# A change to a kernel

A Trainium2 kernel in raw Bass. Each change is traced through the code before it is run; then its result is given, and at the end why.

## The inputs

The reference program's inputs, by name, type and shape:

~~~text
x: float32 [2, 1024, 288]
cond_1152: float32 [2, 288]
L0_cond_P: float32 [288, 64]
L0_cond_W: float32 [2016, 288]
L0_cond_b: float32 [2016]
L1_cond_w_mod: float32 [288, 1728]
L1_cond_b_mod: float32 [1728]
L1_cond_w_qkv: float32 [288, 864]
L1_cond_b_qkv: float32 [864]
L1_cond_g_q: float32 [18]
L1_cond_g_k: float32 [18]
L1_cond_w_proj: float32 [288, 288]
L1_cond_b_proj: float32 [288]
L1_cond_w1: float32 [288, 1152]
L1_cond_b1: float32 [1152]
L1_cond_w2: float32 [1152, 288]
L1_cond_b2: float32 [288]
~~~

## The kernel

This version passes the check below. Parts that the changes do not touch are left out, as marked.

~~~python
from contextlib import ExitStack
import numpy as np
import concourse.bass as bass
from concourse import mybir
F32 = mybir.dt.float32
F16 = mybir.dt.float16
ALU = mybir.AluOpType
ACT = mybir.ActivationFunctionType
AX = mybir.AxisListType
B, T, H = 2, 1024, 288
D = 64
NH, HD = 16, 18
MLP = 4 * H
P128 = 128
TILES = T // P128
NT = B * TILES
KC = 96
NC = H // KC
HG = 4
GROUPS = B * NH // HG
GW = HG * HD
PARTS = 3
ROWS = 64
HP = HG // 2
PV_LAG = 2
EPS = 1e-6
SCORE_BOUND = 60.0
BLK = 8
LAG = 9
SQUARINGS = 8
TAYLOR = 6
ROUNDS = SQUARINGS + TAYLOR
FF = MLP // P128
CH = 256
REM = H - 2 * P128
BIAS = slice(PARTS * REM, PARTS * REM + 2)
REM_ROWS = BIAS.stop
W_SCALE = 64.0
# ... lines 39 to 62 stand in the diff
    at = [[] for _ in range(D + LAG)]
    first = 13
    for n in range(4 * NC):
        at[first + n].append(("angles", n))
    at[31].append(("lower", 0))
    at[33].append(("skew", 0))
    at[35].append(("term", 0))
    for n in range(TAYLOR):
        at[36 + 2 * n].append(("product", n))
        if n + 1 < TAYLOR - 1:
            at[37 + 2 * n].append(("term", n + 1))
    for n in range(TAYLOR, ROUNDS):
        at[48 + 3 * (n - TAYLOR)].append(("product", n))
    rest = [("z0", n) for n in range(NT // 2 * NC)] + [("mod", n) for n in range(4 * NC)]
# ... lines 77 to 82 left out
        while rest and sum(cost.get(kind, 1) for kind, _ in at[it]) < room:
# ... lines 84 to 88 left out
def build(nc, x, x_t, cond_t, P, P_t, W_fold, b_fold, w_mod, b_mod_cols, b_mod, w_qkv, b_qkv, g_q, g_k,
          w_proj, b_proj, w1, b1_cols, w2, b2, out):
    with ExitStack() as ctx:
        def sb(name, shape, dt=F32):
            return ctx.enter_context(nc.sbuf_tensor(name, shape, dt))
        def sem(name):
            return ctx.enter_context(nc.semaphore(name))
        ps = ctx.enter_context(nc.psum_tensor("ps", [P128, 8, 512], F32))
        ident = sb("ident", [P128, P128])
        ident16 = sb("ident16", [P128, P128], F16)
        neg_half = sb("neg_half", [P128, 1])
        x_sb = sb("x_sb", [P128, NT, H])
        o_tok = sb("o_tok", [P128, GROUPS, TILES, GW])
# ... lines 102 to 129 left out
        prob = arena1[:, :].rearrange("p (s q) -> p s q", s=8)
# ... lines 131 to 135 left out
        qk_op = arena2[:, 0:4096].bitcast(F16).rearrange("p (s a h t) -> p s a h t", s=2, a=2, h=HP)
        qk_split = arena2[:, 4096:6144].bitcast(F16).rearrange("p (t a h r) -> p t a h r", t=TILES, a=2, h=HG)
# ... lines 138 to 159 left out
        w1_sb = qk_mem[:, 0:3 * MLP].rearrange("p (c n) -> p c n", c=3)
        w2_sb = qk_mem[:, half_qk:half_qk + FF * H].rearrange("p (m n) -> p m n", m=FF)
        w1_h = arena2[:, 6144:7872].bitcast(F16).rearrange("p (c n) -> p c n", c=3)
        w1_l = arena2[:, 7872:9024].bitcast(F16).rearrange("p (c n) -> p c n", c=2)
# ... lines 164 to 167 left out
        v_op = sb("v_op", [P128, 2, TILES, HG, 32])
        o_acc = sb("o_acc", [P128, T])
        den_inv = sb("den_inv", [P128, TILES, HG])
        q_factor = sb("q_factor", [P128, 1])
# ... lines 172 to 246 left out
        w1_loaded, w2_loaded = sem("w1_loaded"), sem("w2_loaded")
# ... lines 248 to 259 left out
        lowT_psum, lowT_ready, skew_psum, skew_ready = sem("lowT_psum"), sem("lowT_ready"), sem("skew_psum"), sem("skew_ready")
        xp_ready, x_ready, k_psum, k_ready = sem("xp_ready"), sem("x_ready"), sem("k_psum"), sem("k_ready")
        z0_psum, z0_ready = sem("z0_psum"), sem("z0_ready")
        mod_psum, modrow_ready, modT_psum, modcol_ready = sem("mod_psum"), sem("modrow_ready"), sem("modT_psum"), sem("modcol_ready")
        wscaled, wqkv_split = sem("wscaled"), sem("wqkv_split")
        w_half, w_split, hh_ready, hl_ready, xh_ready, xsplit_ready = (
            sem("w_half"), sem("w_split"), sem("hh_ready"), sem("hl_ready"),
            sem("xh_ready"), sem("xsplit_ready"))
        gate_ready, wsum_ready, wscale, wcen_ready, rows_ready = (
            sem("gate_ready"), sem("wsum_ready"), sem("wscale"), sem("wcen_ready"), sem("rows_ready"))
        zslot_ready, xkept, qkv_psum, v_kept = sem("zslot_ready"), sem("xkept"), sem("qkv_psum"), sem("v_kept")
# ... lines 271 to 273 left out
        sq_ready, ssq_ready, kg_ready, hsd_ready, hrstd_ready, qkn_ready = (
            sem("sq_ready"), sem("ssq_ready"), sem("kg_ready"), sem("hsd_ready"), sem("hrstd_ready"), sem("qkn_ready"))
        split_h, split_ready = sem("split_h"), sem("split_ready")
        t_psum, op_ready, s_ready, exp_done, pv_done = sem("t_psum"), sem("op_ready"), sem("s_ready"), sem("exp_done"), sem("pv_done")
        vop_set, vop_ready, oacc_ready, oT_psum, den_ready, o_ready = (
            sem("vop_set"), sem("vop_ready"), sem("oacc_ready"), sem("oT_psum"), sem("den_ready"), sem("o_ready"))
        g_step, flag_ready, row_in, row_turned, row_ops_ready, row_q_ready = (
            sem("g_step"), sem("flag_ready"), sem("row_in"), sem("row_turned"), sem("row_ops_ready"), sem("row_q_ready"))
        row_s, row_max_ready, row_shift_ready, row_exp, row_pt_psum, row_pt_ready, row_o, row_rcp_ready, row_done = (
            sem("row_s"), sem("row_max_ready"), sem("row_shift_ready"), sem("row_exp"), sem("row_pt_psum"), sem("row_pt_ready"),
            sem("row_o"), sem("row_rcp_ready"), sem("row_done"))
# ... lines 285 to 298 left out
        def wait(eng, s, value):
            if not isinstance(value, int) or value > 0:
                eng.wait_ge(s, value)
        def pairs_of(body):
            half = CHUNKS // B
# ... lines 304 to 315 left out
        def where(eng, shifted, body):
            eng.wait_ge(flag_ready, 2)
            ok = eng.value_load(unshifted_ok[0:1, 0:1], min_val=0, max_val=1)
            with eng.If(ok < 1 if shifted else ok > 0):
                body()
        def where_shifted(eng, body):
            where(eng, True, body)
# ... lines 323 to 328 left out
        ROW_TILES = B * NH * TILES
        @block.sync
        def _(sp):
# ... lines 332 to 362 left out
            low = slice(REM, 2 * REM)
            sp.dma_start(wqkv_high[low, 2, :], wrem_low[low, :]).then_inc(rem_moved, 16)
            sp.dma_start(wqkv_high[BIAS.start + 1:BIAS.stop, 2, :], wrem_low[BIAS.start:BIAS.start + 1, :]).then_inc(rem_moved, 16)
            for r in range(2):
                sp.wait_ge(modrow_ready, r + 1)
                for b in range(B):
                    at = (64, 32)[r] + b
# ... lines 370 to 385 left out
        def _(pool):
# ... lines 387 to 503 left out
            def low_part(n, j):
                low = slice(2 * REM, 3 * REM)
# ... lines 506 to 542 left out
            def c_inputs(n, j, b):
                t = n - TILES * b
                wait(pool, oT2_psum, n - 1)
                pool.tensor_copy(o_row[:, j, :].rearrange("p (g f) -> p g f", g=4),
                                 o_tok[:, 4 * b:4 * b + 4, bass.ds(t, 1), :].rearrange("p g t f -> p g (t f)")).then_inc(orow_ready, 1)
                wait(pool, x2_ready, n - 1)
                pool.tensor_tensor(x_gb[:, j, :], x_sb[:, bass.ds(n, 1), :].rearrange("p t f -> p (t f)"),
                                   gate_bias[:, 0, b, :], ALU.add).then_inc(xgb_ready, 1)
            def c_low(n, j):
                low = slice(2 * REM, 3 * REM)
                pool.wait_ge(oT2_ready, n + 1)
                wait(pool, proj_ready, n - 1)
                for rows, cs in ((P128, slice(0, 2)), (PARTS * REM, slice(2, 3))):
                    pool.tensor_copy(oT2_h[0:rows, j, cs, :], oT2[0:rows, j, cs, :]).then_inc(ocast_ready, 1)
                pool.wait_ge(ocast_ready, 2 * n + 2)
                pool.tensor_tensor(oT2_l[:, j, :, :], oT2[:, j, 0:2, :], oT2_h[:, j, 0:2, :], ALU.subtract).then_inc(olow_step, 1)
                pool.wait_ge(olow_step, n + 1)
                pool.tensor_tensor(oT2_h[low, j, 2, :], oT2[low, j, 2, :], oT2_h[low, j, 2, :], ALU.subtract).then_inc(olow_ready, 1)
# ... lines 561 to 565 left out
                pool.tensor_tensor(rstd[:, j:j + 1], var_eps[:, j:j + 1], neg_half[:, 0:1], ALU.pow).then_inc(rstd2_ready, 1)
            def c_out_residual(c_no, n, j, b):
# ... lines 568 to 581 stand in the diff
                if b_next is not None:
                    for j in range(2):
# ... lines 584 to 593 left out
        def _(act):
# ... lines 595 to 657 left out
            def modulate(n, j, b):
                act.wait_ge(xT_psum, n + 1)
                wait(act, low_ready, n - 1)
                for c in range(3):
                    rows = P128 if c < 2 else PARTS * REM
                    ins = act.activation(xT[0:rows, j, c, :], ps[0:rows, 1, P128 * c:P128 * c + P128], ACT.Identity,
# ... lines 664 to 679 left out
            def step_a(n, j, batch):
# ... lines 681 to 683 left out
                wait(act, ssq_ready, n)
# ... lines 685 to 688 left out
                wait(act, hrstd_ready, n)
                act.activation(head_sd, head_ssq, ACT.Sqrt, bias=eps_head[:, :]).then_inc(hsd_ready, 1)
                act.wait_ge(qkv_psum, 3 * n + 3)
                t = n - TILES * batch[0]
                act.activation(v_all[:, 4 * batch[0]:4 * batch[0] + 4, bass.ds(t, 1), :, :].rearrange("p g t h d -> p g (t h d)"),
                               ps[:, 4 + 3 * j, 0:H].rearrange("p (g f) -> p g f", g=4), ACT.Copy, scale=1.0 / W_SCALE).then_inc(v_kept, 1)
                if batch[2] is not None:
# ... lines 696 to 715 stand in the diff
                               bias=row_shift, accum_out=row_den).then_inc(row_exp, 1)
            where_shifted(act, lambda: head_rows(act, lambda g, h, m: None, row_tile_act))
            def c_turn_o(n, j, first=False):
                banks = (C_FIRST_BANKS if first else C_BANKS)[j]
                act.wait_ge(oT2_psum, n + 1)
                wait(act, olow_ready, n - 1)
                for rows, cs in ((P128, slice(0, 2)), (PARTS * REM, slice(2, 3))):
                    ins = act.activation(oT2[0:rows, j, cs, :], ps[0:rows, banks[0], P128 * cs.start:P128 * cs.stop]
                                         .rearrange("p (c k) -> p c k", k=P128), ACT.Copy)
                ins.then_inc(oT2_ready, 1)
            def c_turn_x(n, j, b, first=False):
                banks = (C_FIRST_BANKS if first else C_BANKS)[j]
                act.wait_ge(xT2_psum, n + 1)
                for c in range(3):
                    rows = P128 if c < 2 else PARTS * REM
                    ins = act.activation(xn2T[0:rows, c, P128 * j:P128 * j + P128], ps[0:rows, banks[2], P128 * c:P128 * c + P128],
                                         ACT.Identity, scale=mod_cols[0:rows, 3, c, b:b + 1], bias=mod_cols[0:rows, 2, c, b:b + 1])
                ins.then_inc(xT2_ready, 1)
# ... lines 734 to 751 left out
        def _(pe):
# ... lines 753 to 780 left out
            def angles(n):
# ... lines 782 to 785 left out
                for g in range(4):
                    at = 512 * g + P128 * part
# ... lines 788 to 791 left out
            def head_z0(n):
# ... lines 793 to 798 left out
                for j in range(2):
                    at = P128 * (2 * q % TILES + j)
# ... lines 801 to 821 left out
            def expm_term(n, squaring):
                to, j = 3 + (n + 1) % 2, TAYLOR - n
# ... lines 824 to 836 left out
            def expm_product(n):
                to, j = 3 + (n + 1) % 2, TAYLOR - n
# ... lines 839 to 860 left out
            def modulation(n):
                r, half, c = n // (2 * NC), n // NC % 2, n % NC
# ... lines 863 to 912 left out
            def rotate(n, j, b):
                pe.wait_ge(zslot_ready, n + 1)
                wait(pe, xrot_ready, n)
                pe.matmul(ps[:, 0, 0:H], z_slot[halves(j), :], Y[halves(j), b, :], start=True, stop=True,
                          tile_position=(D * j, 0)).then_inc(rot_ready, 1)
            def turn(n):
                pe.wait_ge(xn_ready, n + 1)
                wait(pe, xT_ready, n)
                for c in range(2):
                    pe.transpose(ps[:, 1, P128 * c:P128 * c + P128], xn[:, P128 * c:P128 * c + P128], ident[:, :])
                for g in range(PARTS):
                    mm = pe.matmul(ps[REM * g:REM * g + REM, 1, 2 * P128:3 * P128], xn[:, 2 * P128:H], ident[:, :],
                                   start=True, stop=True, tile_position=(0, REM * g))
                mm.then_inc(xT_psum, 1)
            def qkv(n, j, a):
                to, cols = ps[:, 2 + 3 * j + a, 0:H], slice(H * a, H * a + H)
                for c in range(2):
# ... lines 930 to 944 stand in the diff
            turn(0)
            rotate(2, 0, 0)
# ... lines 947 to 949 left out
            def step_a(n, j, batch):
                pe.wait_ge(low_ready, n + 1)
                wait(pe, qkn_ready, 2 * n - 2)
                wait(pe, v_kept, n - 1)
# ... lines 954 to 956 left out
                    rotate(n + 3, 1 - j, batch[3])
                if batch[2] is not None:
# ... lines 959 to 1038 stand in the diff
                    for t in range(TILES):
                        mm = pe.transpose(ps[0:HD, 2 * a + t // 4, P128 * (t % 4):P128 * (t % 4) + P128], row_qk[:, a, t, :], ident[:, :])
                mm.then_inc(row_turned, 1)
            def row_tile_pe(g, h, t, n):
# ... lines 1043 to 1047 left out
                for kt in range(TILES):
                    mm = pe.transpose(ps[:, 6 + kt // 4, P128 * (kt % 4):P128 * (kt % 4) + P128], row_p[:, P128 * kt:P128 * kt + P128], ident[:, :])
                mm.then_inc(row_pt_psum, 1)
                pe.wait_ge(row_pt_ready, n + 1)
                for kt in range(TILES):
# ... lines 1053 to 1059 stand in the diff
                banks = (C_FIRST_BANKS if first else C_BANKS)[j]
                pe.wait_ge(orow_ready, n + 1)
                if not first:
                    wait(pe, oT2_ready, n)
                for c in range(2):
                    pe.transpose(ps[:, banks[0], P128 * c:P128 * c + P128], o_row[:, j, P128 * c:P128 * c + P128], ident[:, :])
                for g in range(PARTS):
                    mm = pe.matmul(ps[REM * g:REM * g + REM, banks[0], 2 * P128:3 * P128], o_row[:, j, 2 * P128:H], ident[:, :],
                                   start=True, stop=True, tile_position=(0, REM * g))
                mm.then_inc(oT2_psum, 1)
            def c_project(n, j, first=False):
                banks = (C_FIRST_BANKS if first else C_BANKS)[j]
                pe.wait_ge(olow_ready, n + 1)
                if not first:
                    wait(pe, xT2_ready, n - j)
                to = ps[:, banks[1], 0:H]
# ... lines 1076 to 1078 left out
                pe.matmul(to, oT2_h[0:PARTS * REM, j, 2, :], wp_h[0:PARTS * REM, 2, :], start=False, stop=True).then_inc(proj_ready, 1)
# ... lines 1080 to 1090 left out
            def c_up(c_no, n0, m):
# ... lines 1092 to 1094 left out
                to, cols = ps[:, 3 + m % 3, 0:CH], slice(P128 * m, P128 * m + P128)
                for c in range(2):
                    for i, (w, xs) in enumerate(((w1_h, xn2_h), (w1_h, xn2_l), (w1_l, xn2_h))):
                        pe.matmul(to, w[:, c, cols], xs[:, c, :], start=(c == i == 0), stop=False)
                pe.matmul(to, w1_h[0:PARTS * REM, 2, cols], xn2_h[0:PARTS * REM, 2, :], start=False, stop=True).then_inc(h_psum, 1)
            def c_down(c_no, j, ms):
                if ms.start == 0:
                    wait(pe, gated2_ready[j], c_no)
                tokens = slice(P128 * j, P128 * j + P128)
# ... lines 1104 to 1111 left out
            pe.wait_ge(wproj_split, 2)
            for step in (c_turn_o, c_project):
                for j in range(2):
                    step(j, j, True)
            for j in range(2):
                c_turn_x(j, j, True)
            pe.wait_ge(w_split, 6)
            def chunk_c(c_no, n0, b, b_next):
                for m in range(FF):
                    c_up(c_no, n0, m)
                    if b_next is not None:
                        if m == 0:
                            c_turn_o(n0 + 2, 0)
# ... lines 1125 to 1139 left out
        def _(dve):
# ... lines 1141 to 1164 left out
            def m_step(k):
# ... lines 1166 to 1168 left out
                at, r_at = k // BLK % 2, D + k // BLK
# ... lines 1170 to 1191 left out
            def modulation_columns():
                dve.wait_ge(modT_psum, 2)
                chunks = ((P128, slice(0, 2)), (PARTS * REM, slice(2, 3)))
                for s, (bank, row) in enumerate(((5, 0), (5, 32), (5, 96), (6, 0))):
                    for rows, cs in chunks:
                        src = ps[0:rows, bank, 0:3 * P128].rearrange("p (c q) -> p c q", c=3)[:, cs, row:row + B]
# ... lines 1198 to 1203 left out
            for it in range(D + LAG):
# ... lines 1205 to 1210 left out
                for kind, n in EXTRAS[it - 1] if it > 0 else ():
                    if kind == "modT" and n == 3:
# ... lines 1213 to 1216 left out
            dve.tensor_tensor_reduce(out=junk[:, :], in0=signs[:, :], in1=eye2[0:D, :], scale=-2.0, scalar=0.0,
                                     op0=ALU.mult, op1=ALU.add, accum_out=sign_of[:, :]).then_inc(sign_ready, 1)
            dve.wait_ge(diagrs_ready, D // BLK)
            dve.wait_ge(sign_ready, 1)
            dve.tensor_scalar(Winv[:, :], Z[0:D, D:2 * D], diag_rs[:, 0:1], sign_of[:, 0:1], ALU.mult, ALU.mult).then_inc(winv_ready, 1)
            def tile_of(n):
                return x_sb[:, bass.ds(n, 1), :].rearrange("p t f -> p (t f)")
# ... lines 1224 to 1230 stand in the diff
                    dve.wait_ge(split_h, 2 * g + 1 + a)
                    dve.tensor_tensor(part[low][:, :, a], src[:, :, a], part[0][:, :, a], ALU.subtract).then_inc(split_ready, 1)
                    dve.tensor_copy(part[high][:, :, a], part[0][:, :, a]).then_inc(split_ready, 1)
            def rotated(n, j, stats_of=None):
# ... lines 1235 to 1237 left out
                wait(dve, xkept, n - 1)
# ... lines 1239 to 1245 left out
            def normalise(n, j, stats_of=None):
                dve.wait_ge(rstd_ready, n + 1)
                wait(dve, xT_psum, n)
                if stats_of is not None:
                    dve.wait_ge(stats_ready, stats_of + 1)
                dve.tensor_scalar(xn[:, :], x_cur[:, j, :], mean_var[:, j, 0:1], rstd[:, j:j + 1], ALU.subtract, ALU.mult).then_inc(xn_ready, 1)
            def square_sums(n):
                dve.wait_ge(sq_ready, n + 1)
                dve.tensor_reduce(head_ssq, qk_sq.rearrange("p a (h d) -> p (a h) d", d=HD), AX.X, ALU.add).then_inc(ssq_ready, 1)
            def head_norms(n, t, j, b):
                dve.wait_ge(hsd_ready, n + 1)
                wait(dve, qkn_ready, 2 * n)
                dve.reciprocal(head_rstd, head_sd).then_inc(hrstd_ready, 1)
                dve.wait_ge(hrstd_ready, n + 1)
                for a, src in enumerate((ps[:, 2 + 3 * j, 0:H], ps[:, 3 + 3 * j, 0:H])):
                    dve.tensor_tensor(qkn[:, 4 * b:4 * b + 4, bass.ds(t, 1), a, :, :].rearrange("p g t h d -> p g (t h) d"),
                                      src.rearrange("p (g h d) -> p g h d", g=4, h=HG),
                                      head_rstd[:, 16 * a:16 * a + 16].rearrange("p (g h) -> p g h", g=4).unsqueeze(3)
                                      .broadcast_to([P128, 4, HG, HD]), ALU.mult).then_inc(qkn_ready, 1)
            dve.wait_ge(rows_ready, 2)
            dve.tensor_tensor(xn[:, :], g_row[:, :], g_row[:, :], ALU.mult).then_inc(g_step, 1)
# ... lines 1267 to 1269 left out
            bound = HD * SCORE_BOUND ** 2
            dve.tensor_scalar(unshifted_ok[:, :], var_eps[0:1, 0:1], bound, None, ALU.is_le).then_inc(flag_ready, 1)
# ... lines 1272 to 1282 stand in the diff
            mean_and_variance(1)
            rotated(2, 0)
# ... lines 1285 to 1287 left out
            def step_a(n, j, batch):
                after = batch[3] is not None
                if after:
                    rotated(n + 3, 1 - j)
                    dve.wait_ge(stats_ready, n + 4)
# ... lines 1293 to 1299 stand in the diff
                if after:
                    normalise(n + 3, 1 - j)
                if isinstance(n, int) and n == TILES:
# ... lines 1303 to 1330 stand in the diff
                dve.tensor_scalar(wp_h[0:PARTS * REM, 2, :], w_proj_sb[0:PARTS * REM, 2, :], W_SCALE, None, ALU.mult).then_inc(wproj_half, 1)
                dve.tensor_scalar(wp_h[:, 0:2, :], w_proj_sb[:, 0:2, :], W_SCALE, None, ALU.mult).then_inc(wproj_half, 1)
                dve.wait_ge(wproj_half, 2)
                dve.scalar_tensor_tensor(out=wp_h[low, 2, :], in0=w_proj_sb[low, 2, :], scalar=W_SCALE, in1=wp_h[low, 2, :],
                                         op0=ALU.mult, op1=ALU.subtract).then_inc(wproj_split, 1)
                dve.scalar_tensor_tensor(out=wp_l, in0=w_proj_sb[:, 0:2, :], scalar=W_SCALE, in1=wp_h[:, 0:2, :],
                                         op0=ALU.mult, op1=ALU.subtract).then_inc(wproj_split, 1)
                dve.wait_ge(w1_loaded, 16 * (1 + PARTS))
                dve.tensor_scalar(w1_h[0:PARTS * REM, 2, :], w1_sb[0:PARTS * REM, 2, :], W_SCALE, None, ALU.mult).then_inc(w_half, 1)
                dve.tensor_scalar(w1_h[:, 0:2, :], w1_sb[:, 0:2, :], W_SCALE, None, ALU.mult).then_inc(w_half, 1)
                dve.wait_ge(w_half, 2)
                dve.scalar_tensor_tensor(out=w1_h[low, 2, :], in0=w1_sb[low, 2, :], scalar=W_SCALE, in1=w1_h[low, 2, :],
                                         op0=ALU.mult, op1=ALU.subtract).then_inc(w_split, 1)
                for c in range(2):
                    dve.scalar_tensor_tensor(out=w1_l[:, c, :], in0=w1_sb[:, c, :], scalar=W_SCALE, in1=w1_h[:, c, :],
                                             op0=ALU.mult, op1=ALU.subtract).then_inc(w_split, 1)
                dve.wait_ge(w2_loaded, 16)
                dve.tensor_scalar(w2_h, w2_sb, W_SCALE, None, ALU.mult).then_inc(w_half, 1)
                dve.wait_ge(w_half, 3)
                for ms in (slice(0, 3), slice(3, 6), slice(6, 9)):
# ... lines 1351 to 1365 stand in the diff
                                    qkn[:, bass.ds(g, 1), :, a, bass.ds(h, 1), :].rearrange("p g t h d -> p (g t) h d")).then_inc(row_in, 1)
                dve.tensor_copy(row_v.unsqueeze(2), v_all[:, bass.ds(g, 1), :, bass.ds(h, 1), :].rearrange("p g t h d -> p (g t) h d")).then_inc(row_in, 1)
                dve.wait_ge(row_turned, m + 1)
                dve.tensor_copy(row_ops, ps[0:HD, 0:4, :].rearrange("p (a s) t -> p a (s t)", a=2)).then_inc(row_ops_ready, 1)
            def row_tile_dve(g, h, t, n):
                dve.wait_ge(row_ops_ready, HG * g + h + 1)
                dve.tensor_copy(row_q, row_ops[:, 0, :].rearrange("p (t q) -> p t q", q=P128)[:, bass.ds(t, 1), :].rearrange("p t q -> p (t q)")).then_inc(row_q_ready, 1)
# ... lines 1373 to 1375 left out
                dve.tensor_scalar(row_shift, row_max, -HD ** -0.5, None, ALU.mult).then_inc(row_shift_ready, 1)
# ... lines 1377 to 1379 left out
                dve.reciprocal(row_rcp, row_den).then_inc(row_rcp_ready, 1)
                dve.wait_ge(row_rcp_ready, n + 1)
                dve.wait_ge(row_o, n + 1)
                dve.tensor_scalar(o_tok[:, bass.ds(g, 1), bass.ds(t, 1), :].rearrange("p g t (h d) -> p (g t h) d", d=HD)[:, bass.ds(h, 1), :]
                                  .rearrange("p h d -> p (h d)"), ps[:, 0, 0:HD], row_rcp, None, ALU.mult).then_inc(row_done, 1)
            def row_attention():
                head_rows(dve, row_head_dve, row_tile_dve)
                split_weights()
            where_shifted(dve, row_attention)
            def c_gate(n, j, b, first=False):
                banks = (C_FIRST_BANKS if first else C_BANKS)[j]
                dve.wait_ge(proj_ready, n + 1)
                wait(dve, x2_ready, n)
                dve.scalar_tensor_tensor(out=gated, in0=ps[:, banks[1], 0:H], scalar=1.0 / W_SCALE, in1=gate[:, 0, b, :],
                                         op0=ALU.mult, op1=ALU.mult).then_inc(gated_ready, 1)
            def c_add(n, j, uses):
                dve.wait_ge(gated_ready, n + 1)
                dve.wait_ge(xgb_ready, n + 1)
                wait(dve, xgb2_ready[j], uses)
# ... lines 1399 to 1401 left out
            def c_mean_and_variance(n, j):
                dve.wait_ge(stats2_ready, n + 1)
                wait(dve, rstd2_ready, n - 1)
                dve.bn_aggr(mean_var[:, j, :], stats[:, j, :]).then_inc(mv2_ready, 1)
            def c_normalise(n, j):
                dve.wait_ge(rstd2_ready, n + 1)
                wait(dve, xT2_psum, n - 1)
                dve.tensor_scalar(xn_c[:, j, :], x_cur[:, j, :], mean_var[:, j, 0:1], rstd[:, j:j + 1], ALU.subtract, ALU.mult).then_inc(xn2_ready, 1)
            def split_x(n, j):
                dve.wait_ge(xT2_ready, n + 1)
                cols, low = slice(P128 * j, P128 * j + P128), slice(2 * REM, 3 * REM)
# ... lines 1413 to 1456 left out
    rows, cols = np.triu_indices(D, 1)
# ... lines 1458 to 1463 left out
def rows_of_128(vectors):
    full = vectors[:, :2 * P128].reshape(-1, 2, P128)
    rest = np.tile(vectors[:, 2 * P128:], (1, 4))[:, None, :]
# ... lines 1467 to 1503 left out
~~~

## The check

Each version is built for the chip and then run in the instruction-level simulator with its race detector on. The run must end, and the outputs must be finite and agree with the reference within bounds. A version can fail by a data race, a semaphore race, a deadlock, NaN or inf, wrong values, a read of memory that it has not written, or a refusal by the build. The simulator fills memory that was never written with NaN and refuses most reads of bytes that still belong to an earlier tile.

## Change 1, to the kernel above

~~~diff
--- before.py
+++ after.py
@@ -39,24 +39,11 @@
 CHUNKS = B * T // CH
 SH_MSA, SC_MSA, G_MSA, SH_MLP, SC_MLP, G_MLP = range(6)
 C_BANKS = ((0, 1, 2), (0, 2, 1))
-C_FIRST_BANKS = ((0, 1, 2), (6, 7, 3))
-T_AFTER = {7: 0, 9: 1}
-O_AFTER = 3
-def ring_units():
-    at, pairs = 0, []
-    for v in range(16):
-        units = [("S", 2 * v, at), ("S", 2 * v + 1, at + 1)]
-        at += 2
-        if v == O_AFTER:
-            units.append(("O", 0, at))
-            at += 1
-        if v in T_AFTER:
-            units.append(("T", T_AFTER[v], at))
-            at += 1
-        pairs.append(units)
-    return pairs, -(-at // 3) * 3
-RING_PAIRS, RING_LEN = ring_units()
-RING_AT = {p: (kind, n) for pair in RING_PAIRS for kind, n, p in pair}
+C_FIRST_BANKS = ((0, 1, 2), (4, 5, 3))
+SLOTS = 3
+PV, CHAIN = 6, 7
+O_PIECES = {1: 0, 3: 1}
+T_PIECES = {6: (0, 0), 7: (0, 1), 8: (1, 0), 9: (1, 1)}
 WEIGHT_SUMS = (24, 26, 28)
 WEIGHT_SCALES = (33, 34, 36, 38, 40, 42)
 def head_extras():
@@ -568,14 +555,14 @@
                 wait(pool, y_ready[j], c_no)
                 pool.tensor_tensor(x_gb2[:, j, :], x_cur[:, j, :],
                                    gate_bias[:, 1, b, :], ALU.add).then_inc(xgb2_ready[j], 1)
-            where(pool, False, lambda: pool.wait_ge(o_ready, GROUPS // 2))
+            where(pool, False, lambda: pool.wait_ge(o_ready, GROUPS))
             where_shifted(pool, lambda: pool.wait_ge(row_done, ROW_TILES))
-            pool.wait_ge(t_psum, HP * GROUPS)
+            pool.wait_ge(t_psum, 2 * HP * GROUPS)
             for j in range(2):
                 c_inputs(j, j, 0)
             for j in range(2):
                 c_low(j, j)
-            pool.wait_ge(o_ready, GROUPS)
+            pool.wait_ge(o_ready, 2 * GROUPS)
             for j in range(2):
                 c_rstd(j, j)
             def chunk_c(c_no, n0, b, b_next):
@@ -696,20 +683,15 @@
                     cast(n + 2, j)
             tiles_of(act, step_a)
             def exp_unit(g, u):
-                act.wait_ge(s_ready, 32 * g + u + 1)
+                n = 32 * g + u
+                slot = 2 * (n % SLOTS)
+                act.wait_ge(s_ready, n + 1)
                 wait(act, pv_done, 16 * g + u // 2 - 3)
-                act.activation(prob[:, u % 8, :], ps[:, 2 * slot_of(u):2 * slot_of(u) + 2, :].rearrange("p a q -> p (a q)"),
+                act.activation(prob[:, u % 8, :], ps[:, slot:slot + 2, :].rearrange("p a q -> p (a q)"),
                                ACT.Exp, scale=HD ** -0.5).then_inc(exp_done, 1)
-            def slot_of(u):
-                return next(p for pair in RING_PAIRS for kind, n, p in pair if (kind, n) == ("S", u)) % 3
-            def group_b(g):
+            for g in range(GROUPS):
                 for u in range(32):
                     exp_unit(g, u)
-            group_b(0)
-            with act.Fori(0, GROUPS // 2 - 1) as i:
-                group_b(2 * i + 1)
-                group_b(2 * i + 2)
-            group_b(GROUPS - 1)
             def row_tile_act(g, h, t, n):
                 act.wait_ge(row_shift_ready, n + 1)
                 act.activation(row_p, ps[:, 4:6, :].rearrange("p a q -> p (a q)"), ACT.Exp, scale=HD ** -0.5,
@@ -930,15 +912,12 @@
                     for i, (xs, w) in enumerate(((xT_h, wqkv_high), (xT_h, wqkv_low), (xT_l, wqkv_high))):
                         pe.matmul(to, xs[:, j, c, :], w[:, c, cols], start=(c == i == 0), stop=False)
                 pe.matmul(to, xT_h[0:REM_ROWS, j, 2, :], wqkv_high[0:REM_ROWS, 2, cols], start=False, stop=True).then_inc(qkv_psum, 1)
-            def bank(slot, a):
-                return ps[:, 2 * slot + a, :]
-            def turn_qk(g_next, h, slot):
+            def turn_qk(g_next, h, a, bank):
                 pe.wait_ge(split_ready, 4 * g_next + 4)
-                for a in range(2):
-                    to = bank(slot, a).bitcast(F16)
-                    for t in range(TILES):
-                        mm = pe.transpose(to[:, P128 * t:P128 * t + P128],
-                                          qk_split[:, t, a, 2 * h:2 * h + 2, :].rearrange("p e r -> p (e r)"), ident16[:, :])
+                to = ps[:, bank, :].bitcast(F16)
+                for t in range(TILES):
+                    mm = pe.transpose(to[:, P128 * t:P128 * t + P128],
+                                      qk_split[:, t, a, 2 * h:2 * h + 2, :].rearrange("p e r -> p (e r)"), ident16[:, :])
                 mm.then_inc(t_psum, 1)
             rotate(0, 0, 0)
             rotate(1, 1, 0)
@@ -959,80 +938,74 @@
                     turn(n + 2)
                 if isinstance(n, int) and n == NT - 1:
                     pe.wait_ge(vop_set, 3)
-                    turn_qk(0, 0, 0)
+                    for a in range(2):
+                        turn_qk(0, 0, a, a)
                 qkv(n, j, 2)
             tiles_of(pe, step_a)
-            def slot_free(g, p, before, after):
-                back = (p - 3) % RING_LEN
-                while back not in RING_AT or back < p and (
-                        RING_AT[back][0] == "O" and not before or RING_AT[back][0] == "T" and not after):
-                    back = (back - 3) % RING_LEN
-                kind, n = RING_AT[back]
-                of = g if back < p else g - 1
-                if kind == "S":
-                    wait(pe, exp_done, 32 * of + n + 1)
-                elif kind == "T":
-                    wait(pe, op_ready, HP * of + HP + n + 1)
-                else:
-                    wait(pe, o_ready, of)
-            def scores(g, u, par, slot):
-                kt, a, h = u // 4, u // 2 % 2, u % 2
+            def scores(g, u):
+                a, kt, h = u // 16, u // 2 % TILES, u % 2
+                n = 32 * g + u
+                if n == 2:
+                    pe.wait_ge(qkn_ready, 2 * NT)
+                    pe.wait_ge(v_kept, NT)
+                wait(pe, exp_done, n - SLOTS + 1)
                 if u < 2:
-                    pe.wait_ge(op_ready, HP * g + h + 1)
+                    pe.wait_ge(op_ready, 2 * HP * g + 2 * h + 2)
                 for e in range(2):
                     rows = slice(ROWS * e, ROWS * e + ROWS)
-                    mm = pe.matmul(bank(slot, e), qk_op[rows, 1 - par, 1, h, P128 * kt:P128 * kt + P128],
-                                   qk_op[rows, 1 - par, 0, h, 512 * a:512 * a + 512], start=True, stop=True,
+                    mm = pe.matmul(ps[:, 2 * (n % SLOTS) + e, :], qk_op[rows, 1 - g % 2, 1, h, P128 * kt:P128 * kt + P128],
+                                   qk_op[rows, 1 - g % 2, 0, h, 512 * a:512 * a + 512], start=True, stop=True,
                                    tile_position=(ROWS * e, 0))
                 mm.then_inc(s_ready, 1)
-            def weigh_v(g, w, par):
-                kt, a = w // 2, w % 2
+            def weigh_v(g, w):
+                a, kt = w // TILES, w % TILES
                 pe.wait_ge(exp_done, 32 * g + 2 * w + 2)
-                if w < 2:
-                    pe.wait_ge(vop_ready, g + 1)
-                    wait(pe, oacc_ready, 2 * g + a - 1)
+                if kt == 0:
+                    if a == 0:
+                        pe.wait_ge(vop_ready, g + 1)
+                    wait(pe, oacc_ready, 2 * g + a)
                 for h in range(HG):
-                    mm = pe.matmul(ps[32 * h:32 * h + 32, 6 + a, :], v_op[:, par, kt, h, :],
+                    mm = pe.matmul(ps[32 * h:32 * h + 32, PV, :], v_op[:, g % 2, kt, h, :],
                                    prob[:, (2 * w + h // 2) % 8, 512 * (h % 2):512 * (h % 2) + 512], start=(kt == 0), stop=(kt == TILES - 1),
                                    tile_position=(0, 32 * h))
                 mm.then_inc(pv_done, 1)
-            def turn_o(g, slot):
-                pe.wait_ge(oacc_ready, 2 * g + 2)
-                for t in range(TILES):
-                    mm = pe.transpose(bank(slot, t // 4)[:, P128 * (t % 4):P128 * (t % 4) + P128], o_acc[:, P128 * t:P128 * t + P128],
+            def turn_o(g, i):
+                pe.wait_ge(oacc_ready, 2 * g + 1 + i)
+                for t in range(4 * i, 4 * i + 4):
+                    mm = pe.transpose(ps[:, CHAIN, P128 * (t % 4):P128 * (t % 4) + P128], o_acc[:, P128 * t:P128 * t + P128],
                                       ident[:, :])
                 mm.then_inc(oT_psum, 1)
-            def group_b(g, par, before, after):
+            pe.wait_ge(qkn_ready, 2 * NT - 2)
+            for a in range(2):
+                turn_qk(0, 1, a, 2 + a)
+            for g in range(GROUPS):
                 for v in range(16):
-                    for kind, n, p in RING_PAIRS[v]:
-                        if kind == "S":
-                            slot_free(g, p, before, after)
-                            if not before and n == 2:
-                                pe.wait_ge(qkn_ready, 2 * NT)
-                                pe.wait_ge(v_kept, NT)
-                            scores(g, n, par, p % 3)
-                        elif kind == "T" and after:
-                            slot_free(g, p, before, after)
-                            turn_qk(g + 1, n, p % 3)
-                        elif kind == "O" and before:
-                            slot_free(g, p, before, after)
-                            turn_o(g - 1, p % 3)
-                        if kind == "S" and n % 2 == 1:
-                            if v >= PV_LAG:
-                                weigh_v(g, v - PV_LAG, par)
-                            elif before:
-                                weigh_v(g - 1, 16 - PV_LAG + v, 1 - par)
-            pe.wait_ge(qkn_ready, 2 * NT - 2)
-            turn_qk(0, 1, 1)
-            group_b(0, 0, False, True)
-            with pe.Fori(0, GROUPS // 2 - 1) as i:
-                group_b(2 * i + 1, 1, True, True)
-                group_b(2 * i + 2, 0, True, True)
-            group_b(GROUPS - 1, 1, True, False)
+                    scores(g, 2 * v)
+                    scores(g, 2 * v + 1)
+                    if v >= PV_LAG:
+                        weigh_v(g, v - PV_LAG)
+                    elif g > 0:
+                        weigh_v(g - 1, 16 - PV_LAG + v)
+                    if g > 0 and v in O_PIECES:
+                        i = O_PIECES[v]
+                        if i == 0:
+                            wait(pe, op_ready, 2 * HP * (g + 1))
+                        else:
+                            pe.wait_ge(o_ready, 2 * g - 1)
+                        turn_o(g - 1, i)
+                    if g + 1 < GROUPS and v in T_PIECES:
+                        h, a = T_PIECES[v]
+                        if h == a == 0:
+                            wait(pe, o_ready, 2 * g)
+                        else:
+                            pe.wait_ge(op_ready, 2 * HP * (g + 1) + 2 * h + a)
+                        turn_qk(g + 1, h, a, CHAIN)
             for w in range(16 - PV_LAG, 16):
-                weigh_v(GROUPS - 1, w, 1)
+                weigh_v(GROUPS - 1, w)
+            for i in range(2):
+                wait(pe, o_ready, 2 * GROUPS - 2 + i)
+                turn_o(GROUPS - 1, i)
             pe.wait_ge(exp_done, 32 * GROUPS)
-            turn_o(GROUPS - 1, 2)
             def row_head_pe(g, h, m):
                 pe.wait_ge(row_in, 3 * m + 3)
                 for a in range(2):
@@ -1053,7 +1026,7 @@
                     mm = pe.matmul(ps[:, 0, 0:HD], row_pT[:, P128 * kt:P128 * kt + P128], row_v[:, kt, :], start=(kt == 0), stop=(kt == TILES - 1))
                 mm.then_inc(row_o, 1)
             def row_attention():
-                pe.wait_ge(o_ready, GROUPS)
+                pe.wait_ge(o_ready, 2 * GROUPS)
                 head_rows(pe, row_head_pe, row_tile_pe)
             where_shifted(pe, row_attention)
             def c_turn_o(n, j, first=False):
@@ -1224,7 +1197,7 @@
             def split_qk(g):
                 src = qkn[:, bass.ds(g, 1), :, :, :, :].rearrange("p g t a h d -> p (g t) a h d")
                 part = [qk_split[:, :, :, :, HD * r:HD * r + HD] for r in range(PARTS)]
-                wait(dve, t_psum, HP * g)
+                wait(dve, t_psum, 2 * HP * g)
                 for a in range(2):
                     dve.tensor_copy(part[0][:, :, a], src[:, :, a]).then_inc(split_h, 1)
                 for a, low, high in ((0, 2, 1), (1, 1, 2)):
@@ -1272,11 +1245,13 @@
             dve.tensor_scalar(q_factor[:, :], var_eps[:, 0:1], bound, None, ALU.is_le).then_inc(flag_ready, 1)
             dve.wait_ge(flag_ready, 2)
             dve.wait_ge(x_loaded, 16 * B)
-            def read_operands(g, par, h, slot):
-                dve.wait_ge(t_psum, HP * g + h + 1)
-                dve.tensor_scalar(qk_op[:, 1 - par, 0, h, :], ps[:, 2 * slot, :].bitcast(F16), q_factor[:, :], None, ALU.mult)
-                ins = dve.tensor_copy(qk_op[:, 1 - par, 1, h, :], ps[:, 2 * slot + 1, :].bitcast(F16))
-                ins.then_inc(op_ready, 1)
+            def read_operands(g, h, a, bank):
+                dve.wait_ge(t_psum, 2 * HP * g + 2 * h + a + 1)
+                src = ps[:, bank, :].bitcast(F16)
+                if a == 0:
+                    dve.tensor_scalar(qk_op[:, 1 - g % 2, 0, h, :], src, q_factor[:, :], None, ALU.mult).then_inc(op_ready, 1)
+                else:
+                    dve.tensor_copy(qk_op[:, 1 - g % 2, 1, h, :], src).then_inc(op_ready, 1)
             rotated(0, 0)
             rotated(1, 1, 0)
             normalise(0, 0, 1)
@@ -1293,7 +1268,8 @@
                 square_sums(n)
                 if isinstance(n, int) and n == NT - 1:
                     for h in range(HP):
-                        read_operands(0, 0, h, h)
+                        for a in range(2):
+                            read_operands(0, h, a, 2 * h + a)
                 if after:
                     mean_and_variance(1 - j)
                 head_norms(n, n - TILES * batch[0], j, batch[0])
@@ -1303,28 +1279,32 @@
                     dve.wait_ge(kg_ready, TILES)
                     split_qk(0)
             tiles_of(dve, step_a)
-            def read_output(g):
-                for a in range(2):
-                    dve.wait_ge(pv_done, 16 * g + 15 + a)
-                    dve.tensor_copy(o_acc[:, 512 * a:512 * a + 512], ps[:, 6 + a, :]).then_inc(oacc_ready, 1)
-            def divide_output(g, slot):
-                dve.wait_ge(oT_psum, g + 1)
-                src = ps[:, 2 * slot:2 * slot + 2, :].rearrange("p a (t h d) -> p (a t) h d", h=HG, d=32)
-                dve.reciprocal(den_inv[:, :, :].unsqueeze(3), src[:, :, :, HD:HD + 1]).then_inc(den_ready, 1)
-                dve.wait_ge(den_ready, g + 1)
-                dve.tensor_tensor(o_tok[:, bass.ds(g, 1), :, :].rearrange("p g t (h d) -> p (g t) h d", d=HD), src[:, :, :, 0:HD],
-                                  den_inv[:, :, :].unsqueeze(3).broadcast_to([P128, TILES, HG, HD]), ALU.mult).then_inc(o_ready, 1)
-            units = [(kind, n, p % 3) for pair in RING_PAIRS for kind, n, p in pair if kind != "S"]
-            def group_b(g, par, before, after):
-                if before:
-                    read_output(g - 1)
-                for kind, n, slot in units:
-                    if kind == "T" and after:
-                        if n == 0:
-                            split_qk(g + 1)
-                        read_operands(g + 1, 1 - par, n, slot)
-                    if kind == "O" and before:
-                        divide_output(g - 1, slot)
+            def read_output(g, a):
+                dve.wait_ge(pv_done, 16 * g + 8 * a + 8)
+                wait(dve, oT_psum, 2 * g + a - 1)
+                dve.tensor_copy(o_acc[:, 512 * a:512 * a + 512], ps[:, PV, :]).then_inc(oacc_ready, 1)
+            def divide_output(g, i):
+                dve.wait_ge(oT_psum, 2 * g + 1 + i)
+                src = ps[:, CHAIN, :].rearrange("p (t h d) -> p t h d", h=HG, d=32)
+                half = slice(4 * i, 4 * i + 4)
+                dve.reciprocal(den_inv[:, half, :].unsqueeze(3), src[:, :, :, HD:HD + 1]).then_inc(den_ready, 1)
+                dve.wait_ge(den_ready, 2 * g + 1 + i)
+                dve.tensor_tensor(o_tok[:, g:g + 1, half, :].rearrange("p g t (h d) -> p (g t) h d", d=HD), src[:, :, :, 0:HD],
+                                  den_inv[:, half, :].unsqueeze(3).broadcast_to([P128, 4, HG, HD]), ALU.mult).then_inc(o_ready, 1)
+            def group_b(g):
+                if g > 0:
+                    read_output(g - 1, 1)
+                    divide_output(g - 1, 0)
+                if g + 1 < GROUPS:
+                    split_qk(g + 1)
+                if g > 0:
+                    divide_output(g - 1, 1)
+                if g + 1 < GROUPS:
+                    for h, a in ((0, 0), (0, 1), (1, 0)):
+                        read_operands(g + 1, h, a, CHAIN)
+                if g + 1 < GROUPS:
+                    read_output(g, 0)
+                    read_operands(g + 1, 1, 1, CHAIN)
             def split_weights():
                 low = slice(REM, 2 * REM)
                 dve.wait_ge(proj_loaded, 16 * (2 + PARTS))
@@ -1351,15 +1331,13 @@
                     dve.scalar_tensor_tensor(out=w2_l[:, ms, :], in0=w2_sb[:, ms, :], scalar=W_SCALE, in1=w2_h[:, ms, :],
                                              op0=ALU.mult, op1=ALU.subtract).then_inc(w_split, 1)
             dve.wait_ge(kg_ready, NT)
-            group_b(0, 0, False, True)
-            with dve.Fori(0, GROUPS // 2 - 1) as i:
-                group_b(2 * i + 1, 1, True, True)
-                group_b(2 * i + 2, 0, True, True)
-            group_b(GROUPS - 1, 1, True, False)
+            for g in range(GROUPS):
+                group_b(g)
             dve.wait_ge(vop_ready, GROUPS)
             where(dve, False, split_weights)
-            read_output(GROUPS - 1)
-            divide_output(GROUPS - 1, 2)
+            read_output(GROUPS - 1, 1)
+            for i in range(2):
+                divide_output(GROUPS - 1, i)
             def row_head_dve(g, h, m):
                 for a in range(2):
                     dve.tensor_copy(row_qk[:, a, :, :].unsqueeze(2),
~~~

### Trace

1. The diff, hunk by hunk.
   - Constants: the ring is gone. `SLOTS = 3`, `PV, CHAIN = 6, 7`, `O_PIECES`, `T_PIECES` appear, and `C_FIRST_BANKS[1]` becomes (4, 5, 3).
   - Pool: thresholds on `o_ready` and `t_psum` double.
   - ScalarE: `exp_unit` takes slot n % 3, banks 0 to 5, over an unrolled loop of groups.
   - PE `turn_qk`: one operand `a` per call, one bank, one `t_psum` increment. The first calls use banks 0, 1, then 2, 3.
   - PE group loop: `scores`, `weigh_v` (bank 6), `turn_o` in halves (bank 7), `turn_qk` in four pieces (bank 7), and a tail.
   - PE `row_attention`: waits for `o_ready` 2 * GROUPS.
   - VectorE: `split_qk` threshold, `read_operands` per `a`, `read_output(g, a)`, `divide_output(g, i)`, a new `group_b`, and a new tail.

2. Constants: GROUPS = 2 * 16 // 4 = 8, HP = 2, NT = 16, TILES = 8. Per group the PE makes 32 score units, 16 `pv_done` and 4 `t_psum`. The full plan needs 2 `oacc_ready`, 2 `oT_psum` and 2 `o_ready` per group.

3. Score slots. Unit n goes to banks 2 * (n % 3) and the next, after `wait(pe, exp_done, n - SLOTS + 1)`. For n = 3 that is 1, so unit 0 has been read. For n = 255 it is 253, unit 252. `exp_unit` uses the same n and the same slot. The ring closes.

4. Do the first scores overwrite unread operands? `turn_qk(0, 1, a, 2 + a)` fills banks 2, 3 after `qkn_ready` 30, so tile 14's reads of those banks have ended. Unit 1 writes banks 2, 3 and waits for `op_ready` 0 + 2 + 2 = 4, so all four reads are done. Unit 0 waits for 2, which covers banks 0, 1. Unit 2 writes banks 4, 5 and first waits for `qkn_ready` 32 and `v_kept` 16, which also releases banks 6 and 7 from tile 15 (banks 5, 6, 7). Clear.

5. `prob`: unit u of group g overwrites unit u - 8, whose pair is u // 2 - 4. The wait is `pv_done` at 16g + u // 2 - 3, exactly that pair's completion. In `scores`, a = u // 16 and kt = u // 2 % 8. In `weigh_v`, a = w // 8 and kt = w % 8 with units 2w and 2w + 1. They match.

6. Bank 7 through a middle group, g = 1.
   - At v = 1, `turn_o(0, 0)` waits for `op_ready` 8 (all of groups 0 and 1 read) and `oacc_ready` 1.
   - At v = 3, `turn_o(0, 1)` waits for `o_ready` 1 and `oacc_ready` 2.
   - At v = 6, `turn_qk(2, 0, 0)` waits for `o_ready` 2. The next pieces wait for `op_ready` 9, 10, 11.
   - Each new write follows the last read of bank 7. VectorE takes them in the same order: divide 0, divide 1, three operand reads, then the fourth.

7. `split_qk(g + 1)` waits for `t_psum` 4(g + 1), all turns of group g, before it rewrites `qk_split`. `read_operands(g + 1, ...)` writes the `qk_op` half that group g - 1's scores read. Its `t_psum` wait follows those scores in PE order, and the Trainium skill's TensorE page states that matmuls complete in program order. No race here.

8. `o_acc` and bank 6. `read_output(g, a)` waits for `oT_psum` 2g + a - 1, which is `turn_o(g - 1, a)`, before it rewrites the same half. `weigh_v` at kt = 0 waits for `oacc_ready` 2g + a before it restarts bank 6. For g = 0, a = 1 that is 1, from `read_output(0, 0)`. For g = 1, a = 0 it is 2, from `read_output(0, 1)` in `group_b(1)`. The protection is right wherever both reads are issued.

9. Does VectorE block the PE in a middle group? `read_output(g - 1, 1)` needs `pv_done` 16g, given at v = 1 of group g before `turn_o`. `read_output(g, 0)` needs 16g + 8, given by w = 7 at v = 9, before the fourth turn. VectorE can then supply `oacc_ready` 2g + 1 before w = 8 at v = 10. Groups 0 to 6 flow.

10. Last group, g = 7. Is every `read_output` call made? The calls in `group_b` are `read_output(g - 1, 1)` under `if g > 0:` and `read_output(g, 0)` under `if g + 1 < GROUPS:`.
   - `group_b(0)` makes (0, 0).
   - `group_b(1)` to `group_b(6)` make (0, 1) to (5, 1) and (1, 0) to (6, 0).
   - `group_b(7)` makes (6, 1) only, since 7 + 1 < 8 is false.
   - The tail makes `read_output(GROUPS - 1, 1)`, that is (7, 1).
   - (7, 0) is never issued. Before the tail `oacc_ready` stands at 7 + 7 = 14.

11. The PE in group 7: at v = 10 it calls `weigh_v(7, 8)`, with a = 1 and kt = 0, and runs `wait(pe, oacc_ready, 2 * g + a)`, so it needs 15. `pv_done` is then 16 * 7 + 8 = 120.

12. VectorE in the tail: `read_output(7, 1)` first runs `dve.wait_ge(pv_done, 16 * g + 8 * a + 8)` = 112 + 16 = 128. The missing eight increments lie behind the PE wait for 15, and the fifteenth `oacc_ready` increment lies behind this wait. Could another engine supply it? The only printed increment of `oacc_ready` is in `read_output`, which is VectorE work. The cycle is closed. Since bank 6 is shared by both halves, the wait is not superfluous.

13. Remaining places. Pool's `o_ready` 8 is reached when groups 0 to 3 are divided, and its `t_psum` 32 after the last operand turn. Its later wait for 16 would stay unmet, because `o_ready` stops at 14. `C_FIRST_BANKS[1]` (4, 5, 3) follows `exp_done` 256, so those banks would be free, but that point is not reached. The two `o_tok` halves have matching shapes of 4 tiles by 4 heads by 18. Pool's refill of `v_op` and the gates on the weight loads lie in omitted lines.

14. Weighing: the printed waits on banks 0 to 7, `prob`, `qk_op` and `o_acc` order their accesses, so no earlier race is found. The missing `read_output(7, 0)` is certain on every schedule. The forecast is a hang in the last group, with the PE at `oacc_ready` 15 and VectorE at `pv_done` 128.

Verdict before the run: it deadlocks (chance of passing: 2 in 100).

### Result

The version deadlocked.

~~~text
DeadlockException: Deadlock detected!
simulate(): machine quiescent with 44 timeline(s) still parked — deadlock:
  core 0 I-2157: parked on SemWait { wait: SyncWait { sync_type: semaphore, id: 198, ant_name: Some("s_ready"), wait_mode: sem_ge_imm, wait_value: Some(247), wait_reg: None }, receive_overhead_ns: 4 }
  core 0 I-5643: parked on SemWait { wait: SyncWait { sync_type: semaphore, id: 203, ant_name: Some("oacc_ready"), wait_mode: sem_ge_imm, wait_value: Some(15), wait_reg: None }, receive_overhead_ns: 29 }
  core 0 I-688: parked on SemWait { wait: SyncWait { sync_type: semaphore, id: 230, ant_name: Some("oT2_ready"), wait_mode: sem_ge_imm, wait_value: Some(1), wait_reg: None }, receive_overhead_ns: 35 }
[cut]
~~~

## Trying a fix

Steps 10 to 12 found this fault. The PE's wait for `oacc_ready` 15 is `weigh_v(7, 8)`, and ScalarE's `s_ready` 247 is the next unit behind it. `read_output(7, 0)` must run outside the guard, before `split_weights` and the tail's wait for `pv_done` 128.

~~~diff
--- before.py
+++ after.py
@@ -1303,6 +1303,6 @@
                     for h, a in ((0, 0), (0, 1), (1, 0)):
                         read_operands(g + 1, h, a, CHAIN)
+                read_output(g, 0)
                 if g + 1 < GROUPS:
-                    read_output(g, 0)
                     read_operands(g + 1, 1, 1, CHAIN)
             def split_weights():
~~~

In group 7 the added read waits for `pv_done` 120 and `oT_psum` 13, both supplied before `weigh_v(7, 8)`. It gives `oacc_ready` 15; the tail gives 16, so both last turns and `o_ready` 16 follow. Groups 0 to 6 keep their order. The remaining risk is a fault hidden behind the hang, in the new first banks (4, 5, 3) or in left-out gates on shared memory; the printed counts balance, so a pass is likely. Chance of passing: 82 in 100.

The patched version passed the check.

The run confirms that nothing behind the hang fails the check; the patched version was not run on a chip. The patch cures the fault and keeps the change. It holds `split_weights` back until `pv_done` 120. "must run outside the guard, before `split_weights`" is too strong: the printed cycle needs the read only before the tail's wait for 128. The tail is another place for it, and the order against `split_weights` rests on left-out load gates.

## Why change 1 failed

A wait needs an increment that is issued and does not lie behind the wait itself; the rule comes from the code. Before the change `read_output(g)` looped over both halves and was called for the last group in the tail, so no guard could drop one half. A chip would hang too, since nothing else printed increments `oacc_ready`; not run.

The trace in hindsight. The forecast before the run was right. Step 10 decided it by listing the calls and counting 7 + 7 = 14; steps 11 and 12 closed the cycle, and they hold. Step 13's unmet `o_ready` 16 stems from the same missing read, and the patched version does not have it. Step 13 left the `v_op` refill and the load gates to omitted lines; the verdict did not rest on them. In the failing run the PE did not reach the projection stage. The patched version ran to its end, so its new first banks (4, 5, 3) passed the check along with the rest.

To carry over. When a per-group read is split into halves issued at different places of a software pipeline, list every (group, half) call through the last group and the tail, and compare the increments issued with each wait, especially for halves that share one PSUM bank.
